# A change to a kernel

A Trainium2 kernel in raw Bass. Each change is traced through the code before it is run; then its result is given, and at the end why.

## The inputs

The reference program's inputs, by name, type and shape:

~~~text
x: float32 [3125, 128]
src: int32 [53125]
dst: int32 [53125]
edge_attr_32: float32 [53125, 32]
L0_gnn_W: float32 [128, 128]
L0_gnn_att: float32 [256]
L0_gnn_bias: float32 [128]
L1_gnn_Wq: float32 [128, 128]
L1_gnn_bq: float32 [128]
L1_gnn_Wk: float32 [128, 128]
L1_gnn_bk: float32 [128]
L1_gnn_Wv: float32 [128, 128]
L1_gnn_bv: float32 [128]
L1_gnn_We: float32 [32, 8]
L1_gnn_be: float32 [8]
L1_gnn_Wo: float32 [128, 128]
L1_gnn_bo: float32 [128]
L1_gnn_gamma: float32 [128]
L1_gnn_beta: float32 [128]
~~~

## The kernel

This version passes the check below. Parts that the changes do not touch are left out, as marked.

~~~python
from contextlib import ExitStack
import concourse.bass as bass
from concourse import mybir
F32 = mybir.dt.float32
BF16 = mybir.dt.bfloat16
I32 = mybir.dt.int32
ALU = mybir.AluOpType
ACT = mybir.ActivationFunctionType
AX = mybir.AxisListType
NODES, EDGES, F, ED, H = 3125, 53125, 128, 32, 8
DH = F // H
P = 128
BN = 125
BLOCKS = NODES // BN
# ... lines 15 to 17 left out
GV = P // H
GROUPS = -(-(TILES + BLOCKS - 1) // GV)
VISITS = GROUPS * GV
USED = TILES + BLOCKS - 1
LASTQ = -(-(USED - (GROUPS - 1) * GV) // (P // 32))
QUARTERS = 4 * (GROUPS - 1) + LASTQ
SUMMED = QUARTERS * 4
UNROLL = 3
QV = 4
VP = 112
VK = VISITS // VP
# ... lines 29 to 36 left out
BIG = float(2 ** 100)
# ... lines 38 to 41 left out
FOURS = -(-BLOCKS // 4)
NORM_CHUNKS = 3
# ... lines 44 to 48 left out
def gnn_kernel(nc, x, src, dst, edge_attr, w0, att, bias0, wq, bq, wk, bk, wv, bv, we, be, wo, bo, gamma,
               beta, out):
    ctx = ExitStack()
    def sb(name, shape, dt=F32):
        return ctx.enter_context(nc.sbuf_tensor(name, shape, dt))
    def sem(name):
        return ctx.enter_context(nc.semaphore(name))
    def wait(eng, s, value):
        if not isinstance(value, int) or value > 0:
            if isinstance(s, Signal):
                eng.wait_ge(s.s, s.base + value)
            else:
                eng.wait_ge(s, value)
    with ctx:
# ... lines 63 to 69 left out
        h0b = sb("h0b", [P, VISITS * H])
        h0 = h0b[0:BN, 0:BLOCKS * W0].rearrange("p (b f) -> p b f", f=W0)
        ebias = h0b[:, 0:VISITS * H].rearrange("p (v h) -> p v h", h=H)
# ... lines 73 to 75 left out
        qe = sb("qe", [P, VISITS * H])
        eb_nat = qe[:, 0:VISITS * H]
        q_sb = qe[0:BN, 0:BLOCKS * F].rearrange("p (b f) -> p b f", f=F)
        G = sb("G", [P, UNROLL, GV, W1])
# ... lines 80 to 89 left out
        S = sb("S", [P, UNROLL, GV, BN])
        ST_ = sb("ST", [P, GV, P])
        ST = ST_[0:BN, :, :]
        ST_b = ST_[0:BN, :, :].rearrange("p v e -> p (v e)").bitcast(BF16)[:, 0:GV * P].rearrange("p (v e) -> p v e", v=GV)
        PV = sb("PV", [P, GV, H, SLOT])
        prod = sb("prod", [P, UNROLL, QV * F])
        attr_in = prod
        rows = sb("rows", [P, 2, VISITS])
        chain_pen = rows[0:H, :, :]
        offs = [rows[32 * k + 32:32 * k + 33, 0, :].bitcast(I32) for k in range(3)]
        def views(tensor, start, shapes):
            made, at = [], start
            for parts, shape, dt in shapes:
                size = 1
                for d in shape:
                    size *= d
                v = tensor[0:parts, at:at + size]
                if dt is not F32:
                    v = v.bitcast(dt)
                names = "abc"[:len(shape)]
                made.append(v.rearrange(f"p ({' '.join(names)}) -> p {' '.join(names)}", **dict(zip(names, shape)))
                            if len(shape) > 1 else v)
                at += size
            return made
        S_flat = S[:, :, :, :].rearrange("p k v n -> p (k v n)")
        HT_all = S_flat[:, 0:BLOCKS * BN]
        dst_nat, before_, below, cuts, lid_v, cmpb, iota_i = views(S_flat, 0, (
            (TILES // QV, (QV * P,), I32), (TILES // QV, (2 * (BLOCKS - 1), QV), F32), (TILES // QV, (2, BLOCKS - 1), F32),
            (VP, (7, BLOCKS - 1), F32), (VP, (VK, P), F32), (VP, (3 * VK, BLOCKS - 1), F32), (P, (P,), I32)))
        HT, Rep = views(ST_[:, :, :].rearrange("p v e -> p (v e)"), 0, (
            (P, (2, 3 * BN), F32), (VP, (GK, GV * H), F32)))
        nst_, rows_f = views(PV[:, :, :, :].rearrange("p v h k -> p (v h k)"), 0, (
            (BN, (6, BLOCKS * H), F32), (VP, (VK, ROW), F32)))
        nst = nst_.rearrange("p k (b h) -> p k b h", h=H)
        pen = sb("pen", [P, GROUPS, P + 1], BF16)
        pcur = sb("pcur", [P, UNROLL, P + 1], BF16)
# ... lines 126 to 131 stand in the diff
        es = sb("es", [P, 2, GV, H])
        esT = sb("esT", [P, P])
        smax = sb("smax", [P, P])
        FR = sb("FR", [P, 2, P])
        RH = sb("RH", [P, 2, GV])
        D = sb("D", [H, UNROLL, 2, GV + 1])
        CCM = sb("CCM", [P, 2, GV])
        CC = sb("CC", [P, 2])
        FF = sb("FF", [P, P])
        MM = sb("MM", [P, P])
        DD = sb("DD", [P, 2, P])
        EP = sb("EP", [P, 2, P])
        PS = sb("PS", [P, P])
        DF = sb("DF", [H, 2])
        R8 = sb("R8", [H, H])
        OHF = sb("OHF", [H, BN])
        AL = sb("AL", [BN, H])
        attrT = sb("attrT", [P, QV * P])
        ident = sb("ident", [P, P])
        ones = sb("ones", [P, P])
        iota_n = sb("iota_n", [P, P])
        thr_row = sb("thr_row", [P, BLOCKS - 1])
# ... lines 154 to 162 left out
        FL = sb("FL", [TILES // QV, 2, QV])
# ... lines 164 to 172 left out
        WeBD = sb("WeBD", [P, QV, H])
        rowv = sb("rowv", [BN, 7, F])
        be_r = sb("be_r", [P, H])
        st = sb("st", [BN, 6, BLOCKS])
        halves = sb("halves", [BN, BLOCKS, 6])
        mv = sb("mv", [BN, BLOCKS, 2])
        eps = sb("eps", [BN, 2])
        bank = [ctx.enter_context(nc.psum_tensor(f"bank{i}", [P, 512], F32)) for i in range(8)]
        tp = bank[0:2]
        ex = bank[2:4]
        ms = bank[4:6]
        sT = bank[6]
        sm = bank[7]
        s_dst, s_w0, s_w, s_er, s_bz, s_acc0, s_eps = (sem(n) for n in (
            "dst_in", "first_weights_in", "weights_in", "edge_rows_out", "bias_pad_out", "sums_cleared", "eps_set"))
        s_x = [sem(f"x_in{k}") for k in range(len(X_PARTS))]
        s_tail = sem("attr_tail_out")
        s_attr = [sem(f"attr_in{k}") for k in range(UNROLL)]
        s_rows = sem("rows_in")
        s_const = sem("constants")
        s_pool = sem("pool_done")
# ... lines 194 to 199 stand in the diff
        s_idx0 = sem("first_indices")
        s_watt, s_wps, s_wc = sem("att_blocks"), sem("weights_products"), sem("weights_ready")
        s_tab = [sem("table0_out"), sem("table1_out")]
        s_ebout, s_ebin, s_ebt, s_ebe = sem("bias_rows_out"), sem("bias_rows_in"), sem("bias_transposed"), sem("bias_copied")
        s_ebfin = sem("bias_complete")
        s_out = sem("out_written")
        s_kvb, s_qmm, s_q, s_gain, s_res = (sem(n) for n in (
# ... lines 207 to 213 stand in the diff
                         m_done=GROUPS, dd_ready=2 * GROUPS, p_ready=GROUPS, ps_ready=GROUPS, pT=GROUPS, pcols=GROUPS,
                         pv_ready=QUARTERS, mm_done=SUMMED, acc_added=SUMMED, df=2 * GROUPS, r8_ready=GROUPS,
                         ohf_ready=GROUPS, al_mm=GROUPS, al_ready=GROUPS, rescaled=GROUPS,
                         idx_staged=GROUPS - UNROLL, pcur_ready=GROUPS)
        loop_sem = {k: sem(k) for k in LOOP_SEMS}
        class Layer:
            def __init__(self, n):
                self.sem = {k: sem(f"{k}_{n}") for k in NODE_SEMS} | loop_sem
                self.base = {k: (n == 1) * v for k, v in LOOP_SEMS.items()}
            def __getitem__(self, k):
                return Signal(self.sem[k], self.base.get(k, 0))
        L = [Layer(0), Layer(1)]
        s_gath = [[sem(f"gathered_{u}_{j}") for j in range(GV // QV)] for u in range(UNROLL)]
        a_T, a_Te, a_mm, a_out = sem("attrT_ps"), sem("attrT"), sem("bias_mm"), sem("bias_sb")
        s_fin_on, s_fT, s_fTe, s_fo, s_fh = (sem(n) for n in ("mean_msgs", "msgsT_ps", "msgsT", "projected", "projected_used"))
        NODE_SEMS = NODE_SEMS[:6]
        F_ = Layer("f")
        block = ctx.enter_context(nc.Block())
        def quarters(g):
            return 0 if g < 0 or g >= GROUPS else LASTQ if g == GROUPS - 1 else 4
        def gathered(n, u, j, i):
            rounds = sum(j < quarters(g) for g in range(u, GROUPS, UNROLL))
            return 16 * QV * (i + 1 + n * rounds)
        def node_bank(k):
            return (ex + ms)[k % 4]
        def run_groups(eng, step, behind=2):
            for g in range(UNROLL + 1):
                step(g, g % UNROLL, g // UNROLL, quarters(g), g > 0, quarters(g - 2))
            rounds = (GROUPS - 1) // UNROLL - 1
            with eng.Fori(1, rounds) as i:
                for k in range(UNROLL):
                    step(UNROLL * i + (1 + k), (1 + k) % UNROLL, i + (1 + k) // UNROLL, 4, True, 4)
            for g in range(UNROLL * rounds + 1, GROUPS + behind):
                step(g, g % UNROLL, g // UNROLL, quarters(g), g <= GROUPS, quarters(g - 2))
        def has_attr(g, new):
            return new > 0 and not (isinstance(g, int) and g >= AG)
        def attr_done(q):
            return min(q + 1, AG) if isinstance(q, int) else q + 1
        def restages(g):
            return not (isinstance(g, int) and g + UNROLL >= GROUPS)
        @block.sync
        def _(sp):
# ... lines 256 to 259 left out
            a = 96 * QV * P
            sp.dma_start(dst_nat[0:96, :], dst[0:a].rearrange("(p c) -> p c", p=96)).then_inc(s_dst, 16)
            sp.wait_ge(s_const, 1)
            b = 103 * QV * P
            sp.dma_start(dst_nat[96:103, :], dst[a:b].rearrange("(p c) -> p c", c=QV * P)).then_inc(s_dst, 16)
# ... lines 265 to 271 left out
            for c in range(QV):
                sp.dma_start(WeBD[ED * c:ED * c + ED, c, :], we).then_inc(s_w, 16)
            for k, b in enumerate((bias0, bq, bk, bv, bo, gamma, beta)):
                sp.dma_start(rowv[:, k, :], b.rearrange("(a f) -> a f", a=1).to_broadcast([BN, F])).then_inc(s_w, 16)
            sp.dma_start(be_r[:, :], be.rearrange("(a f) -> a f", a=1).to_broadcast([P, H])).then_inc(s_w, 16)
            m = EDGES - 127 * TILES
            sp.dma_start(attr_tail[0:m, :], edge_attr[127 * TILES:EDGES, :]).then_inc(s_tail, 16)
            sp.dma_start(attr_tail[m:AG * ATTR_C, :], ones[0:AG * ATTR_C - m, 0:ED]).then_inc(s_tail, 16)
# ... lines 280 to 287 left out
            def step(g, u, i, new, mid, old):
                if not has_attr(g, new):
                    return
                wait(sp, a_T, g - UNROLL + 1)
                to = attr_in[:, u, :]
                for lo, hi in ((0, 112), (112, 127)):
                    sp.dma_start(to[lo:hi, :],
                                 bass.AP(tensor=edge_attr.tensor, offset=lo * TILES * ED + g * (ATTR_C * ED),
                                         ap=[[TILES * ED, hi - lo], [1, ATTR_C * ED]])).then_inc(s_attr[u], 16)
                sp.dma_start(to[127:128, :], bass.AP(tensor=attr_tail.tensor, offset=g * (ATTR_C * ED),
# ... lines 298 to 317 left out
        def _(pool):
# ... lines 319 to 324 left out
            then(pool.memset(dst_nat[96:TILES // QV, :], NODES - 1))
# ... lines 326 to 329 left out
            then(pool.memset(ones[:, :], 1.0))
# ... lines 331 to 349 left out
            for t, w, k in ((headmask, H, DH), (Vsel, GV, H)):
                then(pool.affine_select(out=t[:, :], in_=ones[:, 0:w], compare_op=ALU.is_ge, fill=0.0,
# ... lines 352 to 357 left out
            for k in range(VK):
                pool.indirect_dma_start(rows_i[:, k, :], None, edge_rows,
                                        bass.IndirectOffsetOnAxis(ap=tidx[:, k:k + 1], axis=0)).then_inc(s_rows, 16)
            pool.memset(acc[:, :, :], 0.0).then_inc(s_acc0, 1)
            def gathers(n, table, w):
                s = L[n]
                def step(g, u, i, new, mid, old):
                    if n == 1 and isinstance(g, int) and g == UNROLL - 1:
                        pool.wait_ge(s_ebt, VK * H)
                    wait(pool, s["idx_staged"], g - (UNROLL - 1))
                    for j in range(new):
                        wait(pool, s["pv_ready"], 4 * (g - UNROLL) + j + 1)
                        pool.sem_inc(s_go, 1)
                        for v in range(QV * j, QV * j + QV):
                            pool.indirect_dma_start(
                                G[:, u, v, 0:w], None, table,
                                bass.IndirectOffsetOnAxis(ap=idx_stage[:, u, v:v + 1], axis=0)
# ... lines 375 to 382 left out
            for k in range(VK):
                pool.indirect_dma_start(bias_v[:, k, :, :].rearrange("p e h -> p (e h)"), None, bias_rows,
                                        bass.IndirectOffsetOnAxis(ap=tidx[:, k:k + 1], axis=0)).then_inc(s_ebin, 16)
# ... lines 386 to 389 left out
        def _(act):
# ... lines 391 to 394 left out
            act.dma_start(edge_rows[1:FULL, P:ROW],
                          bass.AP(tensor=dst.tensor, offset=P - 1, ap=[[P, FULL - 1], [1, P + 2]])).then_inc(s_er, 16)
# ... lines 397 to 409 left out
            act.activation(WA[:, 0:F], sm[:, 0:F], ACT.Copy).then_inc(s_wc, 1)
            act.activation(WA[:, F:F + 2 * H], sm[:, F:F + 2 * H], ACT.Copy).then_inc(s_wc, 1)
            def spread(s, c):
                wait(act, s["xc"], c + 1)
                b0, nb = CHUNKS[c]
                act.activation(st[:, 4, b0:b0 + nb], mv[:, b0:b0 + nb, 1], ACT.Sqrt, bias=eps[:, 0:1]).then_inc(s.sem["std"], 1)
            def normalised(s, c, to, source, func):
                wait(act, s["scales"], c + 1)
                b0, nb = CHUNKS[c]
                for b in range(b0, b0 + nb):
                    last = act.activation(to[:, b, :], source[:, b, :], func, bias=st[:, 1, b:b + 1], scale=st[:, 5, b:b + 1])
                last.then_inc(s.sem["hn"], 1)
            def features0(n):
                b0, nb = CHUNKS[n]
                wait(act, L[0]["feat"], n + 1)
                got = ex[n % 2][0:BN, 0:nb * (F + 2 * H)].rearrange("p (b f) -> p b f", b=nb)
                act.activation(h0[:, b0:b0 + nb, :], got[:, :, 0:W0], ACT.Copy).then_inc(L[0].sem["feat_out"], 1)
                act.activation(nd[:, b0:b0 + nb, 0:H], got[:, :, W0:W0 + H], ACT.Copy).then_inc(L[0].sem["feat_done"], 1)
            for k in range(len(CHUNKS) + 3):
                if k < len(CHUNKS):
                    spread(L[0], k)
                if 0 <= k - 1 < len(CHUNKS):
                    normalised(L[0], k - 1, hn, xs, ACT.Relu)
                if 0 <= k - 3:
                    features0(k - 3)
# ... lines 435 to 440 stand in the diff
            for k, w in enumerate((H * SLOT, F, 3 * 2 * H)):
                act.activation(offs[k], ex[0][0:1, 0:VISITS], ACT.Copy, scale=float(w)).then_inc(s_vte, 1)
            act.wait_ge(s_vt, 4)
            for k in range(2):
                to = chain_pen[:, k, :].rearrange("p (g v) -> p g v", v=GV)
                act.activation(to[:, :, ::-1] if k else to, bank[4 + k][0:H, 0:VISITS].rearrange("p (g v) -> p g v", v=GV),
                               ACT.Copy, scale=BIG).then_inc(s_vte, 1)
            act.wait_ge(s_vt, 5)
            act.activation(first_lid[:, :], sm[0:H, 256:256 + GROUPS], ACT.Copy).then_inc(s_vte, 1)
            for c in range(-(-GROUPS // 3)):
                ng = min(3, GROUPS - 3 * c)
                act.wait_ge(s_pent, c + 1)
                wait(act, s_penfree, c - 1)
                act.activation(prod[:, c % 2, 0:ng * (P + 2)], ms[c % 2][:, 0:ng * (P + 2)], ACT.Copy,
                               scale=BIG).then_inc(s_pene, 1)
            def layer(n):
                s = L[n]
                pen_f = pen[:, :, :].rearrange("p g e -> p (g e)")
                def evac(g, j):
                    wait(act, s["t_done"], 4 * g + j + 1)
# ... lines 461 to 475 stand in the diff
                        wait(act, s["pT"], q)
                        act.activation(EP[:, 0:k, :], DD[:, 0:k, :], ACT.Exp).then_inc(s.sem["p_ready"], 1)
                    if new:
                        if n == 0:
                            wait(act, s["expanded"], 4 * g + new)
                            wait(act, s["scoreT"], g)
                            wait(act, s["score_parts"], g)
                            act.activation(es[:, :, :, :], ex[0][:, 0:GV * 2 * H].rearrange("p (v k h) -> p k v h", k=2, h=H), ACT.Copy).then_inc(s.sem["es_ready"], 1)
                        if n == 0 and has_attr(g, new):
                            wait(act, a_T, g + 1)
                            wait(act, a_mm, g)
                            act.activation(attrT[:, :], ex[1][:, :], ACT.Copy).then_inc(a_Te, 1)
                    if mid:
                        wait(act, s["al_mm"], q + 1)
                        wait(act, s["rescaled"], q)
                        act.activation(AL[:, :], sm[0:BN, 128:128 + H], ACT.Exp).then_inc(s.sem["al_ready"], 1)
                    if new:
                        wait(act, s["m_done"], g - UNROLL + 1)
                        if n == 0:
                            wait(act, s["ps_ready"], g - UNROLL + 1)
                        act.activation(pcur[:, u, :], pen_f[:, bass.ds(g * (P + 1), P + 1)], ACT.Copy).then_inc(s.sem["pcur_ready"], 1)
                    if new and restages(g):
                        for j in range(new):
                            act.wait_ge(s_gath[u][j], gathered(n, u, j, i))
                        act.activation(idx_stage[:, u, :], idx_all[:, bass.ds((g + UNROLL) * GV, GV)], ACT.Copy).then_inc(s.sem["idx_staged"], 1)
                    if mid:
                        wait(act, s["pT"], q + 1)
                        wait(act, s["mm_done"], GV * q)
                        act.activation(PV[:, :, :, DH:DH + k].rearrange("p v h k -> p (v h) k"),
                                       sT[:, 2 * P:(2 + k) * P].rearrange("p (k c) -> p c k", k=k), ACT.Copy).then_inc(s.sem["pcols"], 1)
                    if n == 0 and has_attr(g, new):
                        wait(act, a_mm, g + 1)
                        act.activation(eb_nat[:, bass.ds(g * (ATTR_C * H), ATTR_C * H)], sm[:, 256:256 + ATTR_C * H],
                                       ACT.Copy).then_inc(a_out, 1)
                run_groups(act, step)
            act.wait_ge(s_penfree, -(-GROUPS // 3))
            layer(0)
            for g in range(GROUPS - UNROLL, GROUPS):
                for j in range(quarters(g)):
                    act.wait_ge(s_gath[g % UNROLL][j], gathered(0, g % UNROLL, j, g // UNROLL))
            act.activation(idx_stage[:, :, :].rearrange("p u v -> p (u v)"), idx_all[:, 0:UNROLL * GV], ACT.Copy).then_inc(s_idx0, 1)
            for k in range(len(CHUNKS) + 1):
                if k < len(CHUNKS):
                    spread(L[1], k)
                if k:
                    normalised(L[1], k - 1, hn, xs, ACT.Relu)
                    b0, nb = CHUNKS[k - 1]
                    wait(act, L[1]["hT_ps"], k)
                    act.activation(HT_all[:, b0 * BN:(b0 + nb) * BN], tp[(k - 1) % 2][:, 0:nb * BN], ACT.Copy).then_inc(L[1].sem["hT"], 1)
            for h in range(H):
                act.wait_ge(s_ebt, VK * (h + 1))
                act.activation(ebias[:, :, h], tp[h % 2][:, 0:VISITS], ACT.Identity, bias=be_r[:, h:h + 1]).then_inc(s_ebe, 1)
            layer(1)
            def msgs_transposed(n):
                act.wait_ge(s_fT, n + 1)
                wait(act, s_fo, n - 1)
                nb = CHUNKS[n][1]
                act.activation(HT[:, n % 2, 0:nb * BN], tp[n % 2][:, 0:nb * BN], ACT.Copy).then_inc(s_fTe, 1)
            for k in range(len(CHUNKS) + 3):
                if k < len(CHUNKS):
                    msgs_transposed(k)
                if 0 <= k - 2 < len(CHUNKS):
                    spread(F_, k - 2)
                if 0 <= k - 3:
                    normalised(F_, k - 3, work, hn, ACT.Identity)
        @block.tensor
        def _(pe):
            regs = [pe.alloc_register(f"pe_off{k}") for k in range(GV)]
            t4 = TILES // QV
            pe.wait_ge(s_fl, 1)
            pe.matmul(bank[2][0:VP, 0:2 * (BLOCKS - 1)], ones[0:t4, 0:VP], below[:, :, :].rearrange("p w b -> p (w b)"),
                      start=True, stop=True).then_inc(s_cuts, 1)
            pe.wait_ge(s_watt, 1)
            pe.transpose(sm[:, 0:F], w0n[:, :], ident[:, :]).then_inc(s_wps, 1)
            pe.matmul(sm[:, F:F + 2 * H], w0n[:, :], attblk[:, :], start=True, stop=True).then_inc(s_wps, 1)
            def transposes(s, n, b0, nb):
                wait(pe, s["hn"], n + 1)
                wait(pe, s["hT"], n - 1)
                for k in range(nb):
                    last = pe.transpose(tp[n % 2][:, k * BN:k * BN + BN], hn[:, b0 + k, :], ident[0:BN, 0:BN])
                last.then_inc(s.sem["hT_ps"], 1)
            wait(pe, s_wc, 2)
            def features(n):
# ... lines 559 to 561 left out
                for k in range(CHUNKS[n][1]):
                    last = pe.matmul(ex[n % 2][0:BN, k * (F + 2 * H):(k + 1) * (F + 2 * H)], HT[:, n % 2, k * BN:k * BN + BN],
                                     WA[:, :], start=True, stop=True)
                last.then_inc(L[0].sem["feat"], 1)
# ... lines 566 to 574 left out
            for k in range(VK):
                last = pe.transpose(tp[0][:, VP * k:VP * k + VP], rows_f[:, k, 0:P], iv)
            last.then_inc(s_vt, 1)
            pe.wait_ge(s_vlid, 1)
            for k in range(VK):
                last = pe.transpose(tp[1][:, VP * k:VP * k + VP], lid_v[:, k, :], iv)
            last.then_inc(s_vt, 1)
            for k in range(VK):
                last = pe.matmul(ex[0][0:1, VP * k:VP * k + VP], vstat[:, 5, k:k + 1], iv, start=True, stop=True)
            last.then_inc(s_vt, 1)
            for m in range(2):
                for k in range(VK):
                    last = pe.matmul(bank[4 + m][0:H, VP * k:VP * k + VP],
                                     chain_b[:, m, k, :], iv, start=True, stop=True)
            last.then_inc(s_vt, 1)
            pe.wait_ge(s_vte, 2)
            pe.matmul(sm[0:H, 256:256 + GROUPS], E0[:, :], lid[:, 0:VISITS:GV], start=True, stop=True).then_inc(s_vt, 1)
            pe.wait_ge(s_const, 3)
            pe.wait_ge(s_vte, 7)
            for c in range(-(-GROUPS // 3)):
                wait(pe, s_pene, c - 1)
                for g in range(3 * c, min(3 * c + 3, GROUPS)):
                    last = pe.matmul(ms[c % 2][:, (g % 3) * (P + 2):(g % 3 + 1) * (P + 2)],
                                     Rep[:, g % GK, :], rows_f[:, g // GK, P:ROW],
                                     start=True, stop=True)
                last.then_inc(s_pent, 1)
            def layer(n):
# ... lines 602 to 604 left out
                def one_hot_T(g, u, j):
                    wait(pe, s["S_ready"], 4 * g + j + 1)
                    wait(pe, s["st_ready"], 4 * g + j - 1)
                    for k in range(QV):
                        last = pe.transpose(tp[j % 2][0:BN, k * P:k * P + P], S[:, u, QV * j + k, :], ident[:, :])
                    last.then_inc(s.sem["t_done"], 1)
                def expand(g, j):
                    wait(pe, s["st_ready"], 4 * g + j + 1)
                    if n:
                        wait(pe, s["qk_done"], 4 * g + j - 1)
                    elif j == 0:
                        wait(pe, s["es_ready"], g)
                    for k in range(QV):
                        v = QV * j + k
                        off = pe.snap(regs[v], min_val=0, max_val=(BLOCKS - 1) * width)
                        if n:
                            last = pe.matmul(ex[j % 2][:, k * F:k * F + F], ST[:, v, :], nodes[:, bass.ds(off, F)], start=True, stop=True)
                            continue
                        for part in range(3):
                            last = pe.matmul(ex[0][:, v * 2 * H:(v + 1) * 2 * H], ST_b[:, v, :],
                                             nodes[:, bass.ds(off + part * 2 * H, 2 * H)], start=part == 0, stop=part == 2)
                    last.then_inc(s.sem["expanded"], 1)
                def sums(g, u, p):
                    r, ur = g - 2, (u + 1) % UNROLL
# ... lines 629 to 633 left out
                    for k in range(2):
                        pe.matmul(ms[p % 2][0:BN, k * 256:k * 256 + H * SLOT], S[:, ur, 2 * p + k, :],
                                  PV[:, 2 * p + k, :, :].rearrange("p h k -> p (h k)"),
                                  start=True, stop=True).then_inc(s.sem["mm_done"], 1)
                def step(g, u, i, new, mid, old):
# ... lines 639 to 648 left out
                    if new:
                        pe.load(regs, offs[1 if n else 2][:, bass.ds(g * GV, GV)])
# ... lines 651 to 664 left out
                    if new:
                        one_hot_T(g, u, 1)
                    if mid:
# ... lines 668 to 671 left out
                        d = D[:, (u + 2) % UNROLL, :, :]
                        for k in range(2):
                            last = pe.matmul(sm[:, 64 + GV * k:64 + GV * k + GV], HselT[:, :, :].rearrange("p v h -> p (v h)"),
                                             d[:, k, k:k + GV], start=True, stop=True)
                        last.then_inc(s.sem["hop2"], 1)
                    if 2 * old > 2:
                        sums(g, u, 2)
                    if new > 2:
# ... lines 680 to 682 left out
                    if new:
                        expand(g, 0)
                        expand(g, 1)
                    if new > 3:
# ... lines 687 to 689 left out
                    if new > 2:
# ... lines 691 to 693 left out
                    if new > 3:
# ... lines 695 to 697 left out
                    if n == 0 and has_attr(g, new):
                        pe.wait_ge(s_attr[u], 48 * (i + 1))
                        wait(pe, a_Te, g)
                        for k in range(QV):
                            last = pe.transpose(ex[1][:, k * P:k * P + P], attr_in[:, u, k * P:k * P + P], ident[:, :])
                        last.then_inc(a_T, 1)
# ... lines 704 to 714 left out
                    if n == 0 and has_attr(g, new):
# ... lines 716 to 718 left out
                        for k in range(QV):
                            last = pe.matmul(sm[:, 256 + 32 * k:256 + 32 * k + 32], attrT[:, k * P:k * P + P],
                                             WeBD[:, :, :].rearrange("p c h -> p (c h)"), start=True, stop=True)
                        last.then_inc(a_mm, 1)
# ... lines 723 to 729 left out
                for b in range(b0, b0 + nb):
                    if b % 2 == 0:
                        wait(pe, s_kvb, b // 2 - 3)
                    pe.matmul(node_bank(b // 2)[0:BN, (b % 2) * 2 * F:(b % 2 + 1) * 2 * F], HT_all[:, b * BN:b * BN + BN],
                              Wqkv[:, F:3 * F], start=True, stop=True).then_inc(L[1].sem["feat"], 1)
            for n, (b0, nb) in enumerate(CHUNKS):
                transposes(L[1], n, b0, nb)
                if n:
                    keys_values(n - 1)
            keys_values(len(CHUNKS) - 1)
            for i in range(FOURS):
                wait(pe, s_kvb, max(p + 1 for p in range(PAIRS) if p % 4 == i % 4))
                wait(pe, s_q, i - 3)
                for b in range(4 * i, min(4 * i + 4, BLOCKS)):
                    last = pe.matmul(node_bank(i)[0:BN, (b % 4) * F:(b % 4 + 1) * F], HT_all[:, b * BN:b * BN + BN],
                                     Wqkv[:, 0:F], start=True, stop=True)
                last.then_inc(s_qmm, 1)
            wait(pe, L[1]["hT"], len(CHUNKS))
            pe.wait_ge(s_ebin, 16 * VK)
            for h in range(H):
                wait(pe, s_ebe, h - 1)
                for k in range(VK):
                    pe.transpose(tp[h % 2][:, VP * k:VP * k + VP], bias_v[:, k, :, h], ident[0:VP, 0:VP]).then_inc(s_ebt, 1)
            pe.wait_ge(s_ebe, H)
            layer(1)
            def projected(n):
                b0, nb = CHUNKS[n]
                pe.wait_ge(s_fTe, n + 1)
                wait(pe, s_fh, n - 1)
                for k in range(nb):
                    last = pe.matmul(ex[n % 2][0:BN, k * F:k * F + F], HT[:, n % 2, k * BN:k * BN + BN], Wo[:, :],
                                     start=True, stop=True)
                last.then_inc(s_fo, 1)
            for n, (b0, nb) in enumerate(CHUNKS):
                pe.wait_ge(s_fin_on, n + 1)
                wait(pe, s_fTe, n - 1)
                for k in range(nb):
                    last = pe.transpose(tp[n % 2][:, k * BN:k * BN + BN], work2[:, b0 + k, :], ident[0:BN, 0:BN])
                last.then_inc(s_fT, 1)
                if n:
                    projected(n - 1)
            projected(len(CHUNKS) - 1)
        @block.vector
        def _(ve):
            n_v = [0]
            def then(ins):
                n_v[0] += 1
                ins.then_inc(s_v, 1)
# ... lines 778 to 780 left out
            ve.memset(idx_all[:, VISITS:], 0).then_inc(s_v, 1)
# ... lines 782 to 785 left out
            t4 = TILES // QV
# ... lines 787 to 791 left out
            then(ve.tensor_copy(FL[:, :, :], dst_nat[:, :].rearrange("p (k c) -> p c k", k=QV)[:, ::P - 1, :]))
            then(ve.tensor_tensor(before_.rearrange("p (w b) k -> p w b k", w=2),
                                  FL[:, :, :].unsqueeze(2).to_broadcast([t4, 2, nb_, QV]),
                                  thr_row[0:t4, :].unsqueeze(1).unsqueeze(3).to_broadcast([t4, 2, nb_, QV]), ALU.is_lt))
# ... lines 796 to 798 left out
            ve.tensor_copy(iota_n[:, :], iota_i[:, :]).then_inc(s_v, 1)
# ... lines 800 to 808 left out
            def visits_by_cut(to, limit, cut, op):
                then(ve.tensor_tensor(cmpb[:, VK * to:VK * to + VK, :], cut.unsqueeze(1).to_broadcast([VP, VK, nb_]),
                                      limit.unsqueeze(2).to_broadcast([VP, VK, nb_]), op))
# ... lines 812 to 822 left out
            def halves_of(s, c, source):
                b0, nb = CHUNKS[c]
                for b in range(b0, b0 + nb):
                    last = ve.bn_stats(halves[:, b, :], source[:, b, :])
                last.then_inc(s.sem["halves"], 1)
            def moments(s, c):
                wait(ve, s["halves"], c + 1)
                b0, nb = CHUNKS[c]
                for b in range(b0, b0 + nb):
                    last = ve.bn_aggr(mv[:, b, :], halves[:, b, :])
                last.then_inc(s.sem["xc"], 1)
# ... lines 834 to 842 left out
            def transposed0(n):
# ... lines 844 to 846 left out
                ve.tensor_copy(HT[:, n % 2, 0:nb * BN], tp[n % 2][:, 0:nb * BN]).then_inc(L[0].sem["hT"], 1)
# ... lines 848 to 859 left out
            def visit_rows():
# ... lines 861 to 866 left out
                then(ve.tensor_tensor(lid_v[:, :, :], rows_f[:, :, P + 1:2 * P + 1],
                                      vstat[:, 6, :].unsqueeze(2).to_broadcast([VP, VK, P]), ALU.subtract))
                then(ve.tensor_copy(chain_b[:, :, :, :].rearrange("p m k h -> p (m k) h"),
                                    vstat[:, 7:9, :].rearrange("p m k -> p (m k)").unsqueeze(2).to_broadcast([VP, 2 * VK, H])))
# ... lines 871 to 905 left out
            for c in range(-(-GROUPS // 3)):
                ng = min(3, GROUPS - 3 * c)
                ve.wait_ge(s_pene, c + 1)
                d = prod[:, c % 2, 0:ng * (P + 2)].rearrange("p (g e) -> p g e", g=ng)
                ve.tensor_tensor(pen[:, 3 * c:3 * c + ng, :], d[:, :, 0:P + 1], d[:, :, 1:P + 2], ALU.subtract).then_inc(s_penfree, 1)
            ve.wait_ge(s_penfree, -(-GROUPS // 3))
            ve.wait_ge(s_vte, 8)
            ve.wait_ge(s_bz, 16)
            def layer(n):
                s = L[n]
                k = 2 - n
                acc_f = acc[:, :, :].rearrange("p b f -> p (b f)")
                def step(g, u, i, new, mid, old):
                    q, r = g - 1, g - 2
                    uq, ur = (u + 2) % UNROLL, (u + 1) % UNROLL
                    score = sT[:, 0:P] if n else smax[:, :]
                    p0 = pcur[:, uq, 0:P]
                    p1 = pcur[:, uq, 1:P + 1]
                    d, e = D[:, uq, :, :], D[:, u, :, :]
                    off = []
                    def load_offsets(k):
                        if old:
# ... lines 928 to 941 stand in the diff
                        ve.wait_ge(s_gath[u][j], gathered(n, u, j, i))
                        wait(ve, s["expanded"], 4 * g + j + 1)
                        wait(ve, s["score_parts"], 4 * g + j - 1)
                        ve.tensor_tensor(prod[:, j % 2, :].rearrange("p (v f) -> p v f", v=QV),
                                         ex[j % 2][:, :].rearrange("p (v f) -> p v f", v=QV),
                                         G[:, u, QV * j:QV * j + QV, 0:F], ALU.mult).then_inc(s.sem["qk_done"], 1)
                    def qk_sum(j):
                        if j >= new or n == 0:
                            return
                        wait(ve, s["qk_done"], 4 * g + j + 1)
                        wait(ve, s["scores_ready"], g)
                        ve.tensor_reduce(raw[:, QV * j:QV * j + QV, :].rearrange("p v h -> p (v h)"),
                                         prod[:, j % 2, :].rearrange("p (c d) -> p c d", d=DH), AX.X,
                                         ALU.add).then_inc(s.sem["score_parts"], 1)
                    def score_sum():
                        if not new or n == 1:
                            return
                        for j in range(new):
                            ve.wait_ge(s_gath[u][j], gathered(n, u, j, i))
                        wait(ve, s["es_ready"], g + 1)
                        wait(ve, s["scores_ready"], g)
                        ve.tensor_tensor(raw[:, :, :], es[:, 0, :, :],
                                         G[:, u, :, F:W0], ALU.add).then_inc(s.sem["score_parts"], 1)
                    def scores():
                        if not new:
                            return
                        wait(ve, s["score_parts"], 4 * g + new if n else g + 1)
# ... lines 969 to 972 left out
                        else:
                            ve.tensor_tensor(sc[:, :, :].rearrange("p v h -> p (v h)"), raw[:, :, :].rearrange("p v h -> p (v h)"),
                                             ebias[:, :, :].rearrange("p v h -> p (v h)")[:, bass.ds(g * P, P)],
# ... lines 976 to 994 left out
                    def edge_maxima():
# ... lines 996 to 999 left out
                        ve.tensor_tensor(RH[:, :, :], Vsel[:, :].unsqueeze(1).to_broadcast([P, 2, GV]),
                                         FR[:, :, P - 1:P].to_broadcast([P, 2, GV]), ALU.mult).then_inc(s.sem["rh_ready"], 1)
                    def visit_scans():
# ... lines 1003 to 1007 left out
                        ve.tensor_tensor_scan(d[:, 0, 1:GV + 1], chain_pen[:, 0, bass.ds(q * GV, GV)], sm[0:H, 0:GV],
                                              d[:, 0, 0:1], ALU.add, ALU.max).then_inc(s.sem["x_done"], 1)
                        ve.tensor_tensor_scan(d[:, 1, GV - 1::-1], chain_pen[:, 1, bass.ds(q * GV, GV)],
# ... lines 1011 to 1016 left out
                    def outer_maxima():
# ... lines 1018 to 1021 left out
                        ve.tensor_tensor(CCM[:, :, :], sm[:, 64:64 + 2 * GV].rearrange("p (k v) -> p k v", k=2),
                                         Vsel[:, :].unsqueeze(1).to_broadcast([P, 2, GV]), ALU.mult).then_inc(s.sem["cc_mul"], 1)
# ... lines 1024 to 1043 left out
                    def differences():
# ... lines 1045 to 1054 left out
                        ve.tensor_scalar(OHF[:, :], iota_n[0:H, 0:BN], first_lid[:, bass.ds(q, 1)], None, op0=ALU.is_equal).then_inc(s.sem["ohf_ready"], 1)
# ... lines 1056 to 1072 left out
                    def weigh(j):
                        if j >= old:
                            return
                        wait(ve, s["pcols"], r + 1)
                        wait(ve, s["mm_done"], GV * r)
                        c0 = F if n else 0
                        rows = G[:, ur, QV * j:QV * j + QV, c0:c0 + F].rearrange("p v (h d) -> p v h d", h=H)
                        ve.tensor_tensor(PV[:, QV * j:QV * j + QV, :, 0:DH], rows,
                                         PV[:, QV * j:QV * j + QV, :, DH:DH + 1].to_broadcast([P, QV, H, DH]), ALU.mult).then_inc(s.sem["pv_ready"], 1)
                    def rescale():
                        if not old:
                            return
                        wait(ve, s["al_ready"], r + 1)
                        wait(ve, s["acc_added"], GV * r)
                        a = acc_f[:, bass.ds(off[0], H * SLOT)].rearrange("p (h k) -> p h k", h=H)
                        ve.tensor_tensor(a, a, AL[:, :].unsqueeze(2).to_broadcast([BN, H, SLOT]), ALU.mult).then_inc(s.sem["rescaled"], 1)
                    def add(v):
                        if v >= old * QV:
                            return
                        if v == 0:
                            wait(ve, s["rescaled"], r + 1)
                        if v % 2 == 0:
                            wait(ve, s["mm_done"], GV * r + v + 2)
                        wait(ve, s["acc_added"], GV * r + v)
# ... lines 1097 to 1103 stand in the diff
                    loop_max()
                    weigh(1)
# ... lines 1106 to 1117 stand in the diff
                    add(3)
                    outer_columns()
                    add(4)
# ... lines 1121 to 1127 stand in the diff
                    add(7)
                    shrink()
                    qk_product(0)
                    add(8)
                    shrink_heads()
                    qk_sum(0)
                    add(9)
                    qk_product(1)
                    add(10)
                    loop_weights()
                    qk_sum(1)
                    add(11)
                    qk_product(2)
                    add(12)
                    qk_sum(2)
                    add(13)
                    qk_product(3)
                    score_sum()
                    add(14)
                    qk_sum(3)
                    add(15)
                    scores()
                    if n == 0 and isinstance(g, int) and g == 1:
                        then(ve.tensor_tensor(xs[:, :, :], xs[:, :, :], rowv[:, 0, :].unsqueeze(1).to_broadcast([BN, BLOCKS, F]), ALU.add))
# ... lines 1152 to 1159 left out
            def part_of(k):
                last = CHUNKS[min(k + NORM_CHUNKS, len(CHUNKS)) - 1]
                return slice(CHUNKS[k][0], last[0] + last[1])
            def loop_norms(b):
                then(ve.tensor_tensor(nst[:, 0, b, :], lsum[:, b, :], pself[:, b, :], ALU.add))
                ve.scalar_tensor_tensor(nst[:, 2, b, :], nst[:, 0, b, :], 0.0, pself[:, b, :], op0=ALU.is_equal,
                                        op1=ALU.add).then_inc(s_v, 1)
                n_v[0] += 1
                then(ve.scalar_tensor_tensor(nst[:, 3, b, :], nst[:, 0, b, :], 0.0, nst[:, 0, b, :], op0=ALU.is_equal,
                                             op1=ALU.add))
                then(ve.reciprocal(nst[:, 4, b, :], nst[:, 3, b, :]))
            def residuals(c):
# ... lines 1172 to 1174 left out
                then(ve.tensor_tensor(flat(hn[:, b, :]), flat(h0[:, b, 0:F]), nst[:, 2, b, :].unsqueeze(3).to_broadcast(wide), ALU.mult))
                then(ve.tensor_tensor(flat(hn[:, b, :]), flat(hn[:, b, :]), accm[:, b, :, :], ALU.add))
                then(ve.tensor_tensor(flat(hn[:, b, :]), flat(hn[:, b, :]), nst[:, 4, b, :].unsqueeze(3).to_broadcast(wide), ALU.mult))
                then(ve.tensor_tensor(xs[:, b, :], hn[:, b, :], xs[:, b, :], ALU.add))
            def keys_values(p):
                nb = min(2, BLOCKS - 2 * p)
                wait(ve, L[1]["feat"], 2 * p + nb)
                ve.tensor_tensor(kv[:, 2 * p:2 * p + nb, :], node_bank(p)[0:BN, 0:nb * 2 * F].rearrange("p (b f) -> p b f", b=nb),
                                 rowv[:, 2:4, :].rearrange("p k f -> p (k f)").unsqueeze(1).to_broadcast([BN, nb, 2 * F]),
# ... lines 1184 to 1203 left out
            for i in range(FOURS):
                nb = min(4, BLOCKS - 4 * i)
                ve.wait_ge(s_qmm, i + 1)
                ve.tensor_tensor(q_sb[:, 4 * i:4 * i + nb, :], node_bank(i)[0:BN, 0:nb * F].rearrange("p (b f) -> p b f", b=nb),
                                 rowv[:, 1, :].unsqueeze(1).to_broadcast([BN, nb, F]), ALU.add).then_inc(s_q, 1)
            ve.wait_ge(s_q, FOURS)
# ... lines 1210 to 1212 left out
            then(ve.tensor_tensor(hn[:, :, :], hn[:, :, :], rowv[:, 4, :].unsqueeze(1).to_broadcast([BN, BLOCKS, F]), ALU.add))
            then(ve.tensor_tensor(xs[:, :, :], xs[:, :, :], rowv[:, 6, :].unsqueeze(1).to_broadcast([BN, BLOCKS, F]), ALU.add))
            ve.wait_ge(s_ebe, H)
            layer(1)
            def messages(c):
# ... lines 1218 to 1223 left out
                ve.tensor_tensor(flat(work2[:, b, :]), accm[:, b, :, :], nst[:, 1, b, :].unsqueeze(3).to_broadcast([BN, nb, H, DH]),
                                 ALU.mult).then_inc(s_fin_on, 1)
            def outcome(c):
# ... lines 1227 to 1229 left out
                ve.tensor_tensor(work[:, b, :], work[:, b, :], rowv[:, 5, :].unsqueeze(1).to_broadcast([BN, nb, F]),
# ... lines 1231 to 1273 left out
~~~

## The check

Each version is built for the chip and then run in the instruction-level simulator with its race detector on. The run must end, and the outputs must be finite and agree with the reference within bounds. A version can fail by a data race, a semaphore race, a deadlock, NaN or inf, wrong values, a read of memory that it has not written, or a refusal by the build. The simulator fills memory that was never written with NaN and refuses most reads of bytes that still belong to an earlier tile.

## Change 1, to the kernel above

~~~diff
--- before.py
+++ after.py
@@ -126,6 +126,7 @@
         idx_all = sb("idx_all", [P, VISITS + UNROLL * GV], I32)
         idx_stage = sb("idx_stage", [P, UNROLL, GV], I32)
         lid = sb("lid", [P, VISITS])
+        minus_lid = sb("minus_lid", [P, VISITS])
         first_lid = sb("first_lid", [H, GROUPS])
         raw = sb("raw", [P, GV, H])
         sc = sb("sc", [P, GV, H])
@@ -194,6 +195,7 @@
         s_v = sem("vector_done")
         s_fl, s_cuts = sem("tiles_below"), sem("tiles_below_summed")
         s_tidx, s_rowsf, s_vlid = sem("tile_index"), sem("rows_as_float"), sem("visit_ids")
+        s_vneg = sem("minus_visit_ids")
         s_vt, s_vte = sem("visit_transposes"), sem("visit_copies")
         s_pent, s_pene = sem("pen_spread"), sem("pen_copied")
         s_penfree = sem("pen_bank_free")
@@ -207,7 +209,7 @@
             "keys_values_complete", "queries_projected", "queries_complete", "gain_applied", "result"))
         s_go = sem("quarters_gathered")
         NODE_SEMS = ("halves", "xc", "std", "inverse", "scales", "hn", "hT_ps", "hT", "feat", "feat_out", "feat_done")
-        LOOP_SEMS = dict(S_ready=QUARTERS, t_done=QUARTERS, st_ready=QUARTERS, expanded=QUARTERS, qk_done=0,
+        LOOP_SEMS = dict(S_ready=QUARTERS, distances=QUARTERS, t_done=QUARTERS, st_ready=QUARTERS, expanded=QUARTERS, qk_done=0,
                          score_parts=GROUPS, scores_ready=GROUPS, es_ready=GROUPS, scoreT=GROUPS, esT_ready=GROUPS,
                          smax_ready=GROUPS, edge_scans=2 * GROUPS, rh_ready=GROUPS, hop1=GROUPS, x_done=GROUPS,
                          carry=GROUPS, u_done=GROUPS, hop2=GROUPS, cc_mul=GROUPS, cc_done=GROUPS, f_done=GROUPS,
@@ -435,6 +437,7 @@
             act.wait_ge(s_vt, 2)
             act.activation(idx_all[:, 0:VISITS], tp[0][:, 0:VISITS], ACT.Copy).then_inc(s_vte, 1)
             act.activation(lid[:, :], tp[1][:, 0:VISITS], ACT.Copy).then_inc(s_vte, 1)
+            act.activation(minus_lid[:, :], tp[1][:, 0:VISITS], ACT.Copy, scale=-1.0).then_inc(s_vneg, 1)
             act.wait_ge(s_vte, 2)
             act.activation(idx_stage[:, :, :].rearrange("p u v -> p (u v)"), idx_all[:, 0:UNROLL * GV], ACT.Copy).then_inc(s_idx0, 1)
             act.wait_ge(s_vt, 3)
@@ -461,15 +464,30 @@
                     wait(act, s["expanded"], 4 * (g - 1) + j + 1)
                     act.activation((ST if n else ST_b)[:, QV * j:QV * j + QV, :],
                                    tp[j % 2][0:BN, :].rearrange("p (v e) -> p v e", v=QV), ACT.Copy).then_inc(s.sem["st_ready"], 1)
+                def one_hot(g, u, j):
+                    if isinstance(g, int) and g == 0 and j == 0:
+                        act.wait_ge(s_vneg, 1)
+                    wait(act, s["mm_done"], GV * (g - UNROLL + 1))
+                    for v in range(QV * j, QV * j + QV):
+                        last = act.activation(S[:, u, v, :], iota_n[:, 0:BN], ACT.Abs,
+                                              bias=minus_lid[:, bass.ds(g * GV + v, 1)])
+                    last.then_inc(s.sem["distances"], 1)
+                    wait(act, s["distances"], 4 * g + j + 1)
+                    act.activation(S[:, u, QV * j:QV * j + QV, :], S[:, u, QV * j:QV * j + QV, :], ACT.Relu,
+                                   bias=ones[:, 0:1], scale=-1.0).then_inc(s.sem["S_ready"], 1)
                 def step(g, u, i, new, mid, old):
                     q = g - 1
                     k = 2 - n
+                    if new:
+                        one_hot(g, u, 0)
                     if mid and n == 0:
                         wait(act, s["scoreT"], q + 1)
                         wait(act, s["dd_ready"], 2 * q)
                         act.activation(esT[:, :], sT[:, P:2 * P], ACT.Copy).then_inc(s.sem["esT_ready"], 1)
                     if new:
                         for j in range(new):
+                            if j + 1 < new:
+                                one_hot(g, u, j + 1)
                             evac(g, j)
                     if mid:
                         wait(act, s["dd_ready"], k * (q + 1))
@@ -928,14 +946,6 @@
                             half = regs[k * GV // 2:(k + 1) * GV // 2]
                             ve.load(half, offs[0][:, bass.ds(r * GV + k * (GV // 2), GV // 2)])
                             off.extend(ve.snap(x, min_val=0, max_val=(BLOCKS - 1) * H * SLOT) for x in half)
-                    def one_hot(j):
-                        if j >= new:
-                            return
-                        wait(ve, s["mm_done"], GV * (g - UNROLL + 1))
-                        ve.tensor_tensor(S[:, u, QV * j:QV * j + QV, :],
-                                         iota_n[:, 0:BN].unsqueeze(1).to_broadcast([P, QV, BN]),
-                                         lid[:, bass.ds(g * GV + QV * j, QV)].unsqueeze(2).to_broadcast([P, QV, BN]),
-                                         ALU.is_equal).then_inc(s.sem["S_ready"], 1)
                     def qk_product(j):
                         if j >= new or n == 0:
                             return
@@ -1097,7 +1107,6 @@
                         a = acc_f[:, bass.ds(off[v], H * SLOT)]
                         o = ms[v % 4 // 2][0:BN, (v % 2) * 256:(v % 2) * 256 + H * SLOT]
                         ve.tensor_tensor(a, a, o, ALU.add).then_inc(s.sem["acc_added"], 1)
-                    one_hot(0)
                     load_offsets(0)
                     weigh(0)
                     load_offsets(1)
@@ -1106,12 +1115,10 @@
                     edge_scans()
                     rescale()
                     edge_maxima()
-                    one_hot(1)
                     add(0)
                     visit_scans()
                     add(1)
                     carry()
-                    one_hot(2)
                     add(2)
                     weigh(2)
                     outer_maxima()
@@ -1121,7 +1128,6 @@
                     forward_maxima()
                     add(5)
                     node_maxima()
-                    one_hot(3)
                     add(6)
                     differences()
                     weigh(3)
~~~

### Trace

1. The diff, hunk by hunk.
 - New SBUF tensor `minus_lid` [128, VISITS], fp32.
 - New semaphore `s_vneg`.
 - New loop semaphore `distances`, QUARTERS increments per layer.
 - ScalarE gains a copy of `tp[1]` scaled by -1 into `minus_lid`, incrementing `s_vneg`.
 - ScalarE gains `one_hot`: Abs into S, then in-place Relu, incrementing `distances` and `S_ready`.
 - ScalarE `step` calls `one_hot(g, u, 0)` before the `esT` copy, and `one_hot(g, u, j + 1)` before `evac(g, j)`.
 - VectorE loses `one_hot(j)` and its four calls, so `S_ready` has a new producer.

2. Constants. `m = EDGES - 127 * TILES` and the 103/104 dst rows fit TILES = 416. USED = 416 + 24 = 440, GROUPS = 28, VISITS = 448, LASTQ = 2, QUARTERS = 4*27 + 2 = 110. `minus_lid` costs 448*4 = 1792 bytes per partition. Many tensors are declared in unprinted lines, so no SBUF total can be formed.

3. Are the values the same? Abs gives |iota - lid|, and Relu of 1 minus that is 1 at distance 0 and 0 at any integer distance of 1 or more. `lid` is a difference of integers held in fp32, so this equals `is_equal`. Abs and Relu are filler functions in every table set, by the Trainium skill's ScalarE page. The bias operands are [128, 1] SBUF columns, a legal form. The bias takes a register offset; the printed code has register offsets on activation inputs and on a VectorE scalar. This closes as to values.

4. `minus_lid`: is `tp[1]` still intact when it is read? ScalarE waits `s_vt` 2, after the `lid_v` transposes. The next PE write to `tp[1]` is `one_hot_T(0, u, 1)`, which waits `S_ready` 2. That comes after ScalarE's `act.wait_ge(s_vneg, 1)`. Closed by that wait.

5. Relu reads what Abs wrote on the same engine. `wait(act, s["distances"], 4 * g + j + 1)` stands between them. For g = 0, j = 0 the value is 1; for g = 10, j = 2 it is 43; for g = 27, j = 1 it is 110. Layer 1 adds base 110, matching 27*4 + 2 increments in layer 0. Counts agree.

6. Slot reuse of S. `one_hot` waits `mm_done` at GV*(g - 2). For g = 3 that is 16, so group 0's sums have finished; for g = 27 it is 400, group 24. Transposes of that slot precede the sums on TensorE. Closed.

7. S aliases `dst_nat`, `cmpb`, `lid_v` and `iota_i` before layer 0. Can ScalarE write S too early? It runs `act.wait_ge(s_penfree, -(-GROUPS // 3))` before `layer(0)`, and VectorE's pen subtractions follow its setup. `iota_n` and `ones` are ordered through that chain as well. What `s_bz` guards is in unprinted lines. Nothing printed fails here.

8. Deadlock? `one_hot(g, 0)` needs TensorE's sums of group g - 3, issued in TensorE step g - 1, and every ScalarE item of steps up to g - 1 comes earlier in its stream. Within step g ScalarE publishes quarter j + 1 before evacuating quarter j, while `one_hot_T(2)` needs only `st_ready` 4g + 1. `esT` now precedes `one_hot(1)`; the printed order puts hop2 right after `one_hot_T(g, u, 1)`, and the score transposes feed scans that precede it. No cycle is visible.

9. HT_all covers 25*125 = 3125 words of S and is read by layer 1's node matmuls. Does ScalarE overwrite it early? Before `layer(1)` it waits `s_ebt` up to VK*8 = 32. Those transposes follow the query matmuls on TensorE, whose matmuls finish in program order by the Trainium skill's TensorE page. Closed.

10. What did the old `S_ready` carry besides S? VectorE ran `ve.wait_ge(s_q, FOURS)` before `layer(1)`, so the first layer-1 `S_ready` implied that all query additions were complete. FOURS = ceil(25/4) = 7. Does TensorE have that order elsewhere? Its query loop runs `wait(pe, s_q, i - 3)`, and at i = 6 the value is 3. Then come `L[1]["hT"]`, `s_ebin`, and `s_ebe`, which ScalarE increments. None of the printed waits reaches `s_q` 7.

11. Layer 1, group 0 by hand on the new code. ScalarE has waited `s_ebt` 32 and incremented `s_ebe` to 8. `one_hot(0, 0, 0)`: `s_vneg` is long set; `mm_done` at 16*(0 - 2) is below zero, so `wait` is skipped. Abs and Relu raise `S_ready`. TensorE transposes; `evac(0, 0)` needs `t_done`, and its `expanded` value is -3, skipped. `st_ready` rises. `expand(0, 0)` waits that, then `wait(pe, s["qk_done"], 4 * g + j - 1)`, value -1 with base 0: skipped. No VectorE event is in this chain.

12. What does `expand(0, 0)` touch? It reads the layer-1 node rows, which with width F and `offs[1]` are the queries in `q_sb`, written by VectorE's `q_sb[:, 4 * i:4 * i + nb, :]` additions under `s_q`. It also writes `ex[0]`. `node_bank(4)` is `ex[0]` and `node_bank(5)` is `ex[1]`; VectorE reads them for additions 5 and 6. TensorE knows only `s_q` 3. So VectorE's read of `ex[0]` against TensorE's write to it, and the write of `q_sb` against the matmul's read, are unordered.

13. Could another route order them? ScalarE's wait on layer-1 gathers comes after all four `evac` calls of step 0. The bias rows arrive through gpsimd DMAs, whose preceding waits (lines 375 to 382) are unprinted. Lines 602 to 604 in TensorE's `layer` have to supply `s`, `nodes` and `width`. The bias transposes take time, but time is not an order. By the Trainium skill's PSUM page, two engines on one bank and quadrant must be kept apart by a semaphore.

14. Weighing. Values, slot reuse, counts and progress hold. The handover into layer 1 lost VectorE's `s_q` guarantee when `S_ready` moved to ScalarE. A race detector sees that on any schedule, unless an unprinted line carries the order. SBUF growth of 1792 bytes is a smaller risk. The forecast is a data race on the query rows and on `ex[0]`/`ex[1]` at the start of layer 1.

Verdict before the run: it fails with a data race (chance of passing: 13 in 100).

### Result

The version failed with a data race.

~~~text
PsumBankConflict: PSUM bank conflict (core 0): PE WRITE(bank2) and the earlier DVE READ(bank2) both use PSUM bank 2, partitions 0-31, and nothing orders them: the earlier instruction is DVE instruction #1408 and engine PE is only synchronized with DVE instructions through #1406.
Prior Instruction I-13169 : DVE TensorTensor wait:S[queries_projected]>=5 out=[dt.float32@qe_set+2048:[[3584, 125], [1, 512]]] in=[dt.float32@bank2_set:[[512, 125], [1, 512]], dt.float32@rowv_set+128:[[896, 125], [0, 4], [1, 128]]] op=AluOpType.add  update:S[queries_complete]++1
Current Instruction I-8342 :  PE Matmult out=[dt.float32@bank2_set:[[512, 128], [1, 128]]] in=[dt.float32@qe_set:R[PE_tmp_8340][[3584, 125], [1, 128]], dt.float32@ST_set:[[2048, 125], [1, 128]]] start_tensor_calc=True stop_tensor_calc=True tile_size=(128, 128) tile_position=(0, 0) 
~~~

## Trying a fix

Steps 10 and 12 found it. DVE #1408, waiting `queries_projected` 5, is the `i = 4` addition: it reads bank2, which is `ex[0]`, and writes qe+2048. PE is synchronized through #1406, the `i = 2` addition behind `s_q` 3. TensorE must wait for all seven.

~~~diff
--- before.py
+++ after.py
@@ -770,4 +770,5 @@
                     pe.transpose(tp[h % 2][:, VP * k:VP * k + VP], bias_v[:, k, :, h], ident[0:VP, 0:VP]).then_inc(s_ebt, 1)
             pe.wait_ge(s_ebe, H)
+            pe.wait_ge(s_q, FOURS)
             layer(1)
             def projected(n):
~~~

`s_q` reaches `FOURS` = 7 only after every query addition, so both the `q_sb` writes and the reads of all node banks precede TensorE's layer 1. Of TensorE's work those additions need only matmuls issued before the wait, so no cycle arises, and 7 is the final count. Layer 0 takes its handover through ScalarE's `s_penfree` wait. The remaining risk is another order that VectorE's `S_ready` carried in layer 1 through left-out lines. A pass is expected. Chance of passing: 87 in 100.

The patched version passed the check.

The pass confirms that `pe.wait_ge(s_q, FOURS)` closes the reported conflict; the patched version was not run on a chip. The wait cures the fault and keeps `one_hot` on ScalarE. It gives up the overlap of TensorE's first layer-1 transposes with the last query additions, an overlap that the version before the change did not have either.

## Why change 1 failed

The rule that decides the case is that two engines on one PSUM bank and quadrant need an order between their accesses. It is in the message and on the PSUM page that step 13 cites.

Before the change, VectorE issued `one_hot` after its own `ve.wait_ge(s_q, FOURS)`, so its first layer-1 `S_ready` protected the banks and `q_sb` alike. That page says an actual overlap raises an error and spoils reads. Bias transposes and copies lie between the two accesses, and whether they would overlap on a chip was not tested.

The trace in hindsight. The forecast of the data race was right. Step 10 decided it, by asking what the old `S_ready` carried; steps 11 and 12 followed it to `ex[0]`.

The "additions 5 and 6" of step 12 count from 1: by `i` they are 4 and 5, as the message shows for `ex[0]`.

Step 12's second pair, the `q_sb` writes against the matmul's read, depends on the values in `offs[1]`, which are not printed. The message shows the matmul reading `qe` at a register offset, but reports only the bank conflict. `ex[1]`, addition 5, is likely the same fault, not named. The patched version has neither, since TensorE there waits for all 7 additions.

Steps 7, 8 and 13 leaned partly on left-out lines. The patched version, built and then run in the simulator, settles the doubts on values, SBUF space and deadlock; it still uses the ScalarE `one_hot`.

To carry over. When a producer moves to another engine under the same semaphore, list everything the old engine had finished before its first increment in each phase, and check that each consumer is still ordered, directly or through other waits, after the part of that work whose memory it touches, reused PSUM banks included.
